# A change to a kernel

A Trainium2 kernel in raw Bass. Each change is traced through the code before it is run; then its result is given, and at the end why.

## The kernel

This version passes the check below. Parts that the changes do not touch are left out, as marked.

~~~python
def gnn_program(nc, x, src, dst, edge_weight, W, W1, b1, gamma, beta, W2, b2, out):
    from contextlib import ExitStack
    import concourse.bass as bass
    from concourse import mybir
    F32, F32R, I32 = mybir.dt.float32, mybir.dt.float32r, mybir.dt.int32
    ALU = mybir.AluOpType
    ACT = mybir.ActivationFunctionType
    P = 128
    N, D = x.shape
    E = src.shape[0]
    HID = W1.shape[1]
    KB = D // P
    MB = HID // P
    EPS = 1e-5
    QUAD = 4
    COLS = -(-E // (P * QUAD)) * QUAD
    GROUPS = COLS // QUAD
    FULL_EDGE_ROWS = E // COLS
    LAST_EDGES = E - FULL_EDGE_ROWS * COLS
    assert FULL_EDGE_ROWS == P - 1
    DUMP_ROWS = P * QUAD
    AHEAD = 4
    ROWS = 4
    CHUNK = P * ROWS
    FULL_CHUNKS = N // CHUNK
    TAIL_NODES = N - FULL_CHUNKS * CHUNK
    TAIL_ROWS = 3
    TAIL_P = TAIL_NODES // TAIL_ROWS
    assert TAIL_P * TAIL_ROWS == TAIL_NODES and TAIL_P <= P and TAIL_P % 16 == 0
    CHUNKS = FULL_CHUNKS + 1
    assert CHUNKS == 2 * GROUPS
    ZERO_PIECES = 40
    ZERO_LEN = N * D // ZERO_PIECES // P
    assert ZERO_PIECES * P * ZERO_LEN == N * D and ZERO_LEN >= DUMP_ROWS * D // P and ZERO_PIECES + AHEAD + 1 <= GROUPS
    COPY_PIECES = 10
    COPY_PARTS = 400
    assert N * D % (COPY_PIECES * COPY_PARTS) == 0
    x1_table = nc.dram_tensor("x1_table", (N + DUMP_ROWS, D), F32, kind="Internal").ap()
    agg_table = nc.dram_tensor("agg_table", (N + DUMP_ROWS, D), F32, kind="Internal").ap()
    def full_chunks(table):
        return table[0:FULL_CHUNKS * CHUNK, :].rearrange("(c p j) d -> c p (j d)", p=P, j=ROWS)
    def tail_chunk(table):
        return table[FULL_CHUNKS * CHUNK:N, :].rearrange("(p j) d -> p (j d)", j=TAIL_ROWS)
    with ExitStack() as ctx:
        def sb(name, shape, dt=F32):
            return ctx.enter_context(nc.sbuf_tensor(name, shape, dt))
        def sem(name):
            return ctx.enter_context(nc.semaphore(name))
# ... lines 49 to 53 left out
        before = sb("before", [P, P])
        gather_ids = [sb(f"gather_ids{i}", [P, COLS], I32) for i in range(2)]
        target_ids = [sb(f"target_ids{i}", [P, COLS], I32) for i in range(2)]
        dump_ids = sb("dump_ids", [P, COLS], I32)
        weights = sb("weights", [P, COLS])
        edge_info = [sb(f"edge_info{i}", [P, GROUPS, 3 * QUAD]) for i in range(2)]
        info_now = [sb(f"info_now{s}", [P, 3 * QUAD]) for s in range(AHEAD)]
        gather_now = [sb(f"gather_now{s}", [P, QUAD], I32) for s in range(AHEAD)]
        scatter_now = [sb(f"scatter_now{s}", [P, QUAD], I32) for s in range(AHEAD)]
        row_norm = [sb(f"row_norm{s}", [P, 2, QUAD]) for s in range(2)]
        row_stats = sb("row_stats", [P, QUAD, 6])
# ... lines 65 to 74 left out
        w_rows = sb("w_rows", [P, KB, D])
        wT_hi = sb("wT_hi", [P, KB, D], F32R)
        wT_lo = sb("wT_lo", [P, KB, D], F32R)
        w1_f = sb("w1_f", [P, KB, HID])
        w1_hi = sb("w1_hi", [P, KB, HID], F32R)
        w1_lo = sb("w1_lo", [P, KB, HID], F32R)
        w2_f = sb("w2_f", [P, MB, D])
        w2_hl = sb("w2_hl", [P, MB, 2, D], F32R)
        b2_bc = sb("b2_bc", [P, D])
        hid_vec = sb("hid_vec", [P, 3, MB])
        b1_v, gamma_v, beta_v = (hid_vec[:, i, :] for i in range(3))
        gram0 = sb("gram0", [P, 2 * D])
        gram_sum = sb("gram_sum", [P, D])
        gram1 = sb("gram1", [P, D + P])
        mu_row = sb("mu_row", [P, D])
        mu_col = sb("mu_col", [P, KB])
        cov = [sb(f"cov{k}", [P, D]) for k in range(KB)]
        w1_cov = w2_f[:, :, :].rearrange("p m d -> p (m d)").rearrange("p (k n) -> p k n", k=KB)
        bn_scale = sb("bn_scale", [P, MB])
        bn_std = sb("bn_std", [P, MB])
        bn_bias = sb("bn_bias", [P, MB])
        bn_mean = sb("bn_mean", [P, MB])
        def carve(arena, start, *shape):
            size = 1
            for n in shape:
                size *= n
            names = "abc"[:len(shape)]
            flat = arena[:, start:start + size]
            tile = flat.rearrange(f"p ({' '.join(names)}) -> p {' '.join(names)}", **dict(zip(names, shape))) if len(shape) > 1 else flat
            return tile, start + size
        def carve_all(arena, *shapes):
            tiles, at = [], 0
            for shape in shapes:
                tile, at = carve(arena, at, *shape)
                tiles.append(tile)
            return tiles
        ARENA = 9728
        ARENA_R = 11264
        arena = sb("arena", [P, ARENA])
        arena_r = sb("arena_r", [P, ARENA_R], F32R)
        LOADS = 4
        x1_in = [sb(f"x1_in{s}", [P, ROWS, D]) for s in range(LOADS)]
        edge_tiles = carve_all(arena, *[(QUAD, D)] * (AHEAD + 4), *[(QUAD * P,)] * 3)
        gathered_rows = edge_tiles[0:AHEAD]
        normed = edge_tiles[AHEAD:AHEAD + 2]
        message = edge_tiles[AHEAD + 2:AHEAD + 4]
        targets_sb = edge_tiles[AHEAD + 4:AHEAD + 6]
        same0, same1, rows_hi0, rows_hi1, rows_lo0, rows_lo1, summed_hi, summed_lo, same_before0, same_before1 = carve_all(
            arena_r, *[(QUAD, QUAD * P)] * 2, *[(QUAD, D)] * 4, *[(KB, QUAD * P)] * 2, *[(QUAD, P)] * 2)
        rows_hi, rows_lo, same_before = [rows_hi0, rows_hi1], [rows_lo0, rows_lo1], [same_before0, same_before1]
        same = [same0, same1]
        same_diagonal = [arena_r[:, s * QUAD * QUAD * P:][:, 0:QUAD * (QUAD + 1) * P].rearrange(
            "p (a x) -> p a x", a=QUAD)[:, :, 0:P] for s in range(2)]
        node_tiles = carve_all(arena, *[(ROWS, D)] * (LOADS + 4), *[(CHUNK,)] * 2)
        agg_in = node_tiles[0:LOADS]
        relu_ln = node_tiles[LOADS:LOADS + 2]
        h = node_tiles[LOADS + 2:LOADS + 4]
        hid = node_tiles[LOADS + 4:LOADS + 6]
        gram_in = carve_all(arena_r, *[(ROWS, 2, D)] * 2)
        node_r = carve_all(arena_r, *[(KB, CHUNK)] * 2, *[(CHUNK,)] * 8)
        hT_hi, hT_lo = node_r[0:2]
        hid_hi, hid_lo = node_r[2:6], node_r[6:10]
        out_sb = [zeros[:, s * ROWS * D:(s + 1) * ROWS * D].rearrange("p (j d) -> p j d", j=ROWS) for s in range(2)]
        ps_a = ctx.enter_context(nc.psum_tensor("ps_a", [P, 4, 512], F32))
        ps_b = ctx.enter_context(nc.psum_tensor("ps_b", [P, 4, 512], F32))
        counts = ps_a[:, 1, 0:QUAD * 2].rearrange("p (b t) -> p b t", t=2)[:, :, 0]
        ids_blank = sem("ids_blank")
        consts_ready = sem("consts_ready")
        ids_loaded = sem("ids_loaded")
        w_loaded = sem("w_loaded")
        w12_loaded = sem("w12_loaded")
        x1_copied = [sem(f"x1_copied{s}") for s in range(2)]
# ... lines 147 to 152 left out
        pool_gate = sem("pool_gate")
        class Layer:
            def __init__(self, n):
# ... lines 156 to 158 left out
                self.gather_ids = gather_ids[1 - n]
                self.info = edge_info[n]
                self.info_ready = sem(f"info_ready_L{n}")
                self.gather_ready = sem(f"gather_ready_L{n}")
                self.gathered = [sem(f"gathered_L{n}_{s}") for s in range(AHEAD)]
                self.moments_ready = sem(f"moments_ready_L{n}")
                self.std_ready = sem(f"std_ready_L{n}")
                self.norm_ready = sem(f"norm_ready_L{n}")
# ... lines 167 to 198 left out
        w12_split = sem("w12_split")
# ... lines 200 to 216 left out
        class Turn:
            def __init__(self, i, per, base):
                self.i, self.per, self.base = i, per, base
            def __add__(self, d):
                return Turn(self.i, self.per, self.base + d)
            @property
            def n(self):
                return self.i * self.per + self.base if self.per else self.base
            def slot(self, slots):
                assert self.per % slots == 0
                return self.base % slots
            def use(self, slots):
                return self.i * (self.per // slots) + self.base // slots if self.per else self.base // slots
            def n_above(self, least):
                return self.per > 0 or self.base > least
            def below(self, end):
                return self.per > 0 or 0 <= self.base < end
        def turns(eng, total, head, tail, step, loop=None):
            for t in range(head):
                step(Turn(0, 0, t))
            passes = (total - head - tail) // AHEAD
            def body(i):
                for u in range(AHEAD):
                    step(Turn(i, AHEAD, head + u))
            if loop:
                loop(passes, body)
            else:
                with eng.Fori(0, passes) as i:
                    body(i)
            for t in range(head + passes * AHEAD, total):
                step(Turn(0, 0, t))
        assert LOADS == 4
        MAIN_PASSES = (CHUNKS - 1 - 3) // LOADS
        def shape_of(n):
            return (TAIL_P, TAIL_ROWS) if isinstance(n, int) and n == CHUNKS - 1 else (P, ROWS)
        def halves(j):
            return range(0, 2), range(2, j)
        def main_schedule(eng, step, loop=None):
            step(0, 0, 0)
            def body(i):
                for u in range(1, LOADS + 1):
                    step(LOADS * i + u, u % LOADS, i + u // LOADS)
# ... lines 259 to 265 left out
        def chunk_schedule(eng, step, single=2):
# ... lines 267 to 271 left out
        def chunk_of(table, c):
            if isinstance(c, int) and c == CHUNKS - 1:
                return tail_chunk(table)
            return full_chunks(table)[bass.ds(c, 1), :, :].rearrange("c p e -> p (c e)")
        def tile_of(tile, c):
            p, j = shape_of(c)
            return tile[0:p, 0:j, :].rearrange("p j d -> p (j d)")
        @block.sync
        def _(sp):
            sp.sem_inc(out_retired, 2)
            def pieces(table):
                return table[0:N, :].rearrange("n d -> (n d)").rearrange("(i a e) -> i a e", i=COPY_PIECES, a=COPY_PARTS)
            def copy_piece(i):
                if i >= 2:
                    sp.wait_ge(x1_copied[i % 2], 16 * (i // 2))
                sp.dma_start(pieces(x1_table)[i], pieces(x)[i]).then_inc(x1_copied[i % 2], 16)
            copy_piece(0)
            sp.wait_ge(ids_blank, 1)
            def load_edges(tile, ids):
                sp.dma_start(tile[0:FULL_EDGE_ROWS, :],
                             ids[0:FULL_EDGE_ROWS * COLS].rearrange("(p c) -> p c", c=COLS)).then_inc(ids_loaded, 16)
                sp.dma_start(tile[FULL_EDGE_ROWS:P, 0:LAST_EDGES],
                             ids[FULL_EDGE_ROWS * COLS:E].rearrange("(p c) -> p c", p=1)).then_inc(ids_loaded, 16)
            for i, ids in ((1, dst), (0, src)):
                load_edges(gather_ids[i], ids)
                load_edges(target_ids[i], ids)
            load_edges(weights, edge_weight)
            sp.dma_start(w_rows[:, :, :], W.rearrange("(b p) i -> p b i", p=P)).then_inc(w_loaded, 16)
            sp.wait_ge(consts_ready, 1)
            for table in (x1_table, agg_table):
                sp.dma_start(table[N:N + DUMP_ROWS, :].rearrange("(p j) d -> p (j d)", p=P),
                             zeros[:, 0:QUAD * D]).then_inc(dump_zeroed, 16)
            for i in range(1, COPY_PIECES):
                copy_piece(i)
            agg_pieces = agg_table[0:N, :].rearrange("n d -> (n d)").rearrange("(i p e) -> i p e", i=ZERO_PIECES, p=P)
            def zero_piece(i):
                sp.wait_ge(layers[0].normed_ready, i + AHEAD + 2)
                sp.dma_start(agg_pieces[bass.ds(i, 1), :, :].rearrange("i p e -> p (i e)"), zeros[:, :]).then_inc(agg_zeroed, 16)
            def load_w1():
                sp.dma_start(w1_f[:, :, :], W1.rearrange("(k p) n -> p k n", p=P)).then_inc(w12_loaded, 16)
            def load_w2():
                sp.dma_start(w2_f[:, :, :], W2.rearrange("(m p) n -> p m n", p=P)).then_inc(w12_loaded, 16)
            def load_vectors():
                sp.dma_start(b2_bc[:, :], b2.rearrange("(a n) -> a n", a=1).to_broadcast([P, D])).then_inc(w12_loaded, 16)
                with nc.allow_non_contiguous_dma(reason="three vectors of HID values, once"):
                    for i, v in enumerate((b1, gamma, beta)):
                        sp.dma_start(hid_vec[:, i, :], v.rearrange("(m p) -> p m", p=P)).then_inc(w12_loaded, 16)
            BETWEEN = ZERO_PIECES // 4
            for part, load in enumerate((load_w1, load_w2, load_vectors, None)):
                with sp.Fori(part * BETWEEN, (part + 1) * BETWEEN) as i:
                    zero_piece(i)
                if load:
                    load()
            sp.wait_ge(layers[0].retired, GROUPS + AHEAD)
            def load_stats(c, s, k):
                sp.wait_ge(stats_taken, c + 1)
                sp.dma_start(tile_of(x1_in[s], c), chunk_of(x1_table, c)).then_inc(stats_loaded[s], 16)
            chunk_schedule(sp, load_stats)
            sp.wait_ge(stats_taken, CHUNKS + 2)
            def load_gram_x(t):
                s = t.slot(LOADS)
                sp.dma_start(tile_of(x1_in[s], t.n), chunk_of(x1_table, t.n)).then_inc(gram_x_loaded[s], 16)
            def load_gram_agg(t):
                s = t.slot(LOADS)
                sp.dma_start(tile_of(agg_in[s], t.n), chunk_of(agg_table, t.n)).then_inc(gram_a_loaded[s], 16)
            def load_gram(t):
                if t.n_above(LOADS - 1):
                    sp.wait_ge(gram_h, t.n + 1)
                    load_gram_x(t)
                load_gram_agg(t)
# ... lines 342 to 346 left out
            def load_main(n, s):
                sp.dma_start(tile_of(x1_in[s], n), chunk_of(x1_table, n)).then_inc(main_loaded[s], 16)
                sp.dma_start(tile_of(agg_in[s], n), chunk_of(agg_table, n)).then_inc(main_loaded[s], 16)
# ... lines 350 to 359 left out
            STORE_PASSES = (CHUNKS - LOADS - 1) // LOADS
# ... lines 361 to 365 left out
        @block.gpsimd
        def _(pool):
            dump_pattern = [[0, GROUPS], [1, QUAD]]
            for t in (dump_ids, target_ids[0], target_ids[1]):
                pool.iota(t[:, :], pattern=dump_pattern, base=N, channel_multiplier=QUAD)
            pool.memset(gather_ids[0][:, :], 0)
            pool.memset(gather_ids[1][:, :], 0)
            pool.memset(weights[:, :], 0.0).then_inc(ids_blank, 1)
            pool.memset(zeros[:, :], 0.0).then_inc(consts_ready, 1)
            pool.memset(node_moments[:, :, :, :], 1.0)
            pool.memset(eps_col[:, :], EPS)
            pool.memset(ident[:, :], 0.0)
            pool.memset(ones[:, :], 1.0).then_inc(consts_ready, 1)
            pool.wait_ge(consts_ready, 2)
            pool.affine_select(out=ident[:, :], in_=ident[:, :], compare_op=ALU.not_equal, fill=1.0,
                               base=0, pattern=[[-1, P]], channel_multiplier=1)
            pool.affine_select(out=before[:, :], in_=ones[:, :], compare_op=ALU.is_gt, fill=0.0,
                               base=0, pattern=[[1, P]], channel_multiplier=-1).then_inc(consts_ready, 1)
            for l in layers:
                pool.sem_inc(l.retired, AHEAD)
            def gather(l, t):
                s = t.slot(AHEAD)
                for a in range(QUAD):
                    pool.indirect_dma_start(gathered_rows[s][:, a, :], None, l.gather_from,
                                            bass.IndirectOffsetOnAxis(ap=gather_now[s][:, a:a + 1], axis=0)
                                            ).then_inc(l.gathered[s], 16)
            def scatter(l, t):
                for a in range(QUAD):
                    pool.indirect_dma_start(l.scatter_to,
                                            bass.IndirectOffsetOnAxis(ap=scatter_now[t.slot(AHEAD)][:, a:a + 1], axis=0),
                                            message[t.slot(2)][:, a, :], None, compute_op=ALU.add
                                            ).then_inc(l.scattered[t.slot(2)], 16)
            def gather_next(l, t):
                pool.wait_ge(l.gather_ready, t.n + 1)
                pool.wait_ge(l.normed_ready, t.n - AHEAD + 1)
                pool.sem_inc(pool_gate, 1)
                gather(l, t)
            def step(l, t):
                pool.wait_ge(l.scatter_ready, t.n + 3)
                pool.wait_ge(l.message_ready, t.n + 3)
                pool.sem_inc(pool_gate, 1)
                scatter(l, t)
                if (t + (AHEAD + 1)).below(GROUPS):
                    gather_next(l, t + (AHEAD + 1))
                pool.wait_ge(l.scattered[t.slot(2)], (t.use(2) + 1) * (16 * QUAD))
                pool.sem_inc(l.retired, 1)
            for l in layers:
                for g in range(AHEAD):
                    pool.wait_ge(l.gather_ready, g + 1)
                    gather(l, Turn(0, 0, g))
                gather_next(l, Turn(0, 0, AHEAD))
                if l.n == 0:
                    for s in range(2):
                        pool.wait_ge(x1_copied[s], 16 * COPY_PIECES // 2)
                    pool.wait_ge(dump_zeroed, 32)
                else:
                    pool.wait_ge(agg_zeroed, 16 * ZERO_PIECES)
                turns(pool, GROUPS, 2, AHEAD + 1, lambda t: step(l, t))
        @block.scalar
        def _(act):
            act.wait_ge(wT_done, 1)
            act.activation(wT_hi[:, :, :].rearrange("p k o -> p (k o)"), ps_a[:, 0, 0:KB * D], ACT.Copy).then_inc(wT_ready, 1)
            for l in layers:
                act.sem_inc(l.message_ready, 2)
# ... lines 430 to 436 left out
            def std(l, t):
                s = t.slot(2)
                act.wait_ge(l.moments_ready, t.n + 1)
                act.activation(row_std[s][:, :], row_moments[s][:, :, 1], ACT.Sqrt, bias=eps_col[:, :]).then_inc(l.std_ready, 1)
            def norm(l, t):
# ... lines 442 to 445 left out
                if l.n == 1:
                    act.wait_ge(l.message_done, t.n + 1)
                for a in range(QUAD):
                    ins = act.activation(normed[s][:, a, :], gathered_rows[t.slot(AHEAD)][:, a, :], ACT.Relu,
                                         scale=row_norm[s][:, 0, a:a + 1], bias=row_norm[s][:, 1, a:a + 1])
                ins.then_inc(l.normed_ready, 1)
            def weigh(l, t):
                s = t.slot(2)
                act.wait_ge(l.normed_ready, t.n + 1)
                for a in range(QUAD):
                    act.activation(rows_hi[s][:, a, :], normed[s][:, a, :], ACT.Copy,
                                   scale=info_now[t.slot(AHEAD)][:, QUAD + a:QUAD + a + 1]).then_inc(l.rows_hi_ready, 1)
# ... lines 458 to 467 left out
            def edges(l, t):
                if (t + 1).below(GROUPS):
                    take_targets(l, t + 1)
                if (t + -1).below(GROUPS):
                    take_message(l, t + -1)
                if (t + 2).below(GROUPS):
                    std(l, t + 2)
                if l.n == 0 and t.below(GROUPS):
                    take_sums(l, t)
                if l.n == 0 and (t + 1).below(GROUPS):
                    weigh(l, t + 1)
                if (t + 2).below(GROUPS):
                    norm(l, t + 2)
            for l in layers:
                edges(l, Turn(0, 0, -2))
                edges(l, Turn(0, 0, -1))
                turns(act, GROUPS + 1, 1, 3, lambda t: edges(l, t))
            act.wait_ge(stats_done, CHUNKS)
            act.activation(node_std[:, :, :], node_moments[:, :, :, 1], ACT.Sqrt, bias=eps_col[:, :]).then_inc(node_std_ready, 1)
            def relu_norm(c, s, load):
                p, j = shape_of(c)
                for r in range(j):
                    ins = act.activation(relu_ln[s][0:p, r, :], x1_in[load][0:p, r, :], ACT.Relu,
                                         scale=norm_now[s][0:p, 0, r:r + 1], bias=norm_now[s][0:p, 1, r:r + 1])
                return ins
# ... lines 493 to 542 left out
        def _(dve):
            class Chain:
                def __init__(self):
                    self.before, self.n = 0, 0
                def then(self, ins):
                    self.n += 1
                    ins.then_inc(dve_step, 1)
                    return self.n
                def wait(self, number=None):
                    dve.wait_ge(dve_step, self.before + (self.n if number is None else number))
            chain = Chain()
            def looped(count, per, body):
                start = chain.before + chain.n
                with dve.Fori(0, count) as i:
                    chain.before, chain.n = i * per + start, 0
                    body(i)
                    assert chain.n == per, chain.n
                chain.before, chain.n = start + count * per, 0
            dve.wait_ge(ids_loaded, 16 * 10)
            for n in range(2):
                view = lambda t: t[:, :].rearrange("p (g a) -> p g a", a=QUAD)
                chain.then(dve.tensor_copy(edge_info[n][:, :, 0:QUAD], view(target_ids[n])))
                chain.then(dve.tensor_copy(edge_info[n][:, :, QUAD:2 * QUAD], view(weights)))
                chain.then(dve.tensor_copy(edge_info[n][:, :, 2 * QUAD:3 * QUAD], view(dump_ids)))
                chain.wait()
                dve.tensor_tensor(edge_info[n][:, :, 2 * QUAD:3 * QUAD], edge_info[n][:, :, 2 * QUAD:3 * QUAD],
                                  edge_info[n][:, :, 0:QUAD], ALU.subtract).then_inc(info_built, 1)
            dve.wait_ge(info_built, 2)
            def pick_gather(l, t):
                dve.tensor_copy(gather_now[t.slot(AHEAD)][:, :],
                                l.gather_ids[:, bass.ds(t.n * QUAD, QUAD)]).then_inc(l.gather_ready, 1)
            def pick_info(l, t):
                if t.n_above(1):
                    dve.wait_ge(l.scatter_ready, t.n + -1)
                dve.tensor_copy(info_now[t.slot(AHEAD)][:, :],
                                l.info[:, bass.ds(t.n, 1), :].rearrange("p g i -> p (g i)")).then_inc(l.info_ready, 1)
            def row_statistics(l, t):
                dve.wait_ge(l.gathered[t.slot(AHEAD)], (t.use(AHEAD) + 1) * (16 * QUAD))
                for a in range(QUAD):
                    ins = dve.bn_stats(row_stats[:, a, :], gathered_rows[t.slot(AHEAD)][:, a, :])
                return chain.then(ins)
            def row_aggregates(l, t, number):
                chain.wait(number)
                if (t + AHEAD).below(GROUPS):
                    pick_gather(l, t + AHEAD)
                for a in range(QUAD):
                    ins = dve.bn_aggr(row_moments[t.slot(2)][:, a, :], row_stats[:, a, :])
                ins.then_inc(l.moments_ready, 1)
# ... lines 591 to 648 left out
            def keep_aggregates(c, s, number):
                p, j = shape_of(c)
                chain.wait(number)
                dve.tensor_copy(node_moments[0:p, bass.ds(c, 1), 0:j, :].rearrange("p c j t -> p (c j t)"),
                                chunk_moments[s][0:p, 0:j, :].rearrange("p j t -> p (j t)")).then_inc(stats_done, 1)
            def edge_step(l, t):
                here, next1, next2 = (u.below(GROUPS) for u in (t, t + 1, t + 2))
                sums, nodes = here and l.n == 0, here and l.n == 1
                if (t + 3).below(GROUPS):
                    pick_info(l, t + 3)
                if next2:
                    rows = row_statistics(l, t + 2)
                if nodes:
                    nodes0 = node_statistics(t.n * 2, 0, t.n)
                if next1 and l.n == 0:
                    compare(l, t + 1)
                if next2:
                    row_aggregates(l, t + 2, rows)
                if next1 and l.n == 1:
                    compare(l, t + 1)
                if nodes:
                    nodes0 = node_aggregates(t.n * 2, 0, nodes0)
                if next1:
                    compare_before(l, t + 1)
                if nodes:
                    nodes1 = node_statistics(t.n * 2 + 1, 1, t.n)
                if sums:
                    sums_low(l, t, 0)
                if next2:
                    rstd = row_rstd(l, t + 2)
                if nodes:
                    keep_aggregates(t.n * 2, 0, nodes0)
                if sums:
                    sums_low(l, t, 1)
                if here:
                    moved = dump_shift(l, t)
                if nodes:
                    nodes1 = node_aggregates(t.n * 2 + 1, 1, nodes1)
                if next2:
                    row_shift(l, t + 2, rstd)
                if here:
                    scatter_rows(l, t, moved)
                if l.n == 0 and next1:
                    weigh_low(l, t + 1)
                if nodes:
                    keep_aggregates(t.n * 2 + 1, 1, nodes1)
# ... lines 695 to 703 left out
            dve.tensor_tensor(wT_lo[:, :, :].rearrange("p k o -> p (k o)"), ps_a[:, 0, 0:KB * D],
                              wT_hi[:, :, :].rearrange("p k o -> p (k o)").bitcast(F32), ALU.subtract).then_inc(wT_ready, 1)
            EDGE = 3
            NODE = 4
            for l in layers:
                for g in range(AHEAD):
                    pick_gather(l, Turn(0, 0, g))
                if l.n == 1:
                    dve.wait_ge(layers[0].scatter_ready, GROUPS + 2)
                pick_info(l, Turn(0, 0, 0))
                if l.n == 1:
                    dve.wait_ge(w12_loaded, 16 * 6)
                    chain.then(dve.tensor_copy(w1_hi[:, :, :], w1_f[:, :, :]))
                    chain.then(dve.tensor_copy(w2_hl[:, :, 0, :], w2_f[:, :, :]))
                    chain.wait()
                    dve.tensor_tensor(w1_lo[:, :, :], w1_f[:, :, :], w1_hi[:, :, :].bitcast(F32), ALU.subtract)
                    dve.tensor_tensor(w2_hl[:, :, 1, :], w2_f[:, :, :], w2_hl[:, :, 0, :].bitcast(F32),
                                      ALU.subtract).then_inc(w12_split, 1)
                    dve.wait_ge(layers[0].retired, GROUPS + AHEAD)
                edge_step(l, Turn(0, 0, -2))
                edge_step(l, Turn(0, 0, -1))
                turns(dve, GROUPS, 1, AHEAD + 2, lambda t: edge_step(l, t),
                      loop=lambda passes, body: looped(passes, AHEAD * (EDGE + NODE * l.n), body))
            dve.wait_ge(node_std_ready, 1)
            chain.then(dve.reciprocal(node_rstd[:, :, :], node_std[:, :, :]))
            chain.wait()
            chain.then(dve.scalar_tensor_tensor(node_shift[:, :, :], node_moments[:, :, :, 0], -1.0, node_rstd[:, :, :],
                                                ALU.mult, ALU.mult))
            chain.wait()
            def pick_norm(c, s):
                dve.tensor_copy(norm_now[s][:, 0, :], node_rstd[:, bass.ds(c, 1), :].rearrange("p c j -> p (c j)"))
                dve.tensor_copy(norm_now[s][:, 1, :], node_shift[:, bass.ds(c, 1), :].rearrange("p c j -> p (c j)")).then_inc(norm_picked, 1)
# ... lines 736 to 904 left out
            def edges(l, t):
                if l.n == 0:
                    sum_rows(l, t)
                else:
                    count(l, t)
                    sum_messages(l, t)
                if (t + 2).below(GROUPS):
                    spread(l, t + 2)
                if l.n == 0:
                    count(l, t)
                    multiply(l, t)
# ... lines 916 to 1010 left out
def kernel(x, src, dst, edge_weight, L0_gnn_W, L1_gnn_W1, L1_gnn_b1, L1_gnn_gamma, L1_gnn_beta, L1_gnn_W2, L1_gnn_b2):
# ... lines 1012 to 1019 left out
    aps = {name: nc.dram_tensor(f"in_{name}", arrays[f"in_{name}"].shape,
                                mybir.dt.from_np(arrays[f"in_{name}"].dtype), kind="ExternalInput").ap()
           for name in given}
    out = nc.dram_tensor("out", arrays["in_x"].shape, mybir.dt.float32, kind="ExternalOutput").ap()
# ... lines 1024 to 1027 left out
~~~

## The check

Each version is built for the chip and then run in the instruction-level simulator with its race detector on. The run must end, and the outputs must be finite and agree with the reference within bounds. A version can fail by a data race, a semaphore race, a deadlock, NaN or inf, wrong values, a read of memory that it has not written, or a refusal by the build. The simulator fills memory that was never written with NaN and refuses most reads of bytes that still belong to an earlier tile. The race detector takes semaphore waits and drains, with what follows from them, as order. Queue order serves between TensorE's matmuls and transposes, except in the row-tile case below; on another engine it does not order a compute instruction's write after an earlier compute instruction's read, whatever the distance. It also counts as data races, when nothing orders them, two engines on one PSUM bank and 32-partition quadrant, reads included; two matmuls from different row tiles of one tiling mode into one bank and quadrant; and two Pool instructions in which different Q7 cores both read or both write the same 16 partitions, the cores being counted from each operand's start partition. A wait on an engine's compute instruction covers its earlier compute instructions. Most reads of SBUF or PSUM bytes last written under another tensor's name are refused, padding included.

## Change 1, to the kernel above

~~~diff
--- before.py
+++ after.py
@@ -18,8 +18,12 @@
     FULL_EDGE_ROWS = E // COLS
     LAST_EDGES = E - FULL_EDGE_ROWS * COLS
     assert FULL_EDGE_ROWS == P - 1
+    EVEN_ROWS = FULL_EDGE_ROWS // 16 * 16
+    LOAD_PARTS = 16 * 3
     DUMP_ROWS = P * QUAD
     AHEAD = 4
+    RING = (20, 8)
+    LEAD = (22, 8)
     ROWS = 4
     CHUNK = P * ROWS
     FULL_CHUNKS = N // CHUNK
@@ -58,7 +62,6 @@
         weights = sb("weights", [P, COLS])
         edge_info = [sb(f"edge_info{i}", [P, GROUPS, 3 * QUAD]) for i in range(2)]
         info_now = [sb(f"info_now{s}", [P, 3 * QUAD]) for s in range(AHEAD)]
-        gather_now = [sb(f"gather_now{s}", [P, QUAD], I32) for s in range(AHEAD)]
         scatter_now = [sb(f"scatter_now{s}", [P, QUAD], I32) for s in range(AHEAD)]
         row_norm = [sb(f"row_norm{s}", [P, 2, QUAD]) for s in range(2)]
         row_stats = sb("row_stats", [P, QUAD, 6])
@@ -75,21 +78,10 @@
         w_rows = sb("w_rows", [P, KB, D])
         wT_hi = sb("wT_hi", [P, KB, D], F32R)
         wT_lo = sb("wT_lo", [P, KB, D], F32R)
-        w1_f = sb("w1_f", [P, KB, HID])
-        w1_hi = sb("w1_hi", [P, KB, HID], F32R)
-        w1_lo = sb("w1_lo", [P, KB, HID], F32R)
-        w2_f = sb("w2_f", [P, MB, D])
-        w2_hl = sb("w2_hl", [P, MB, 2, D], F32R)
         b2_bc = sb("b2_bc", [P, D])
         hid_vec = sb("hid_vec", [P, 3, MB])
         b1_v, gamma_v, beta_v = (hid_vec[:, i, :] for i in range(3))
-        gram0 = sb("gram0", [P, 2 * D])
-        gram_sum = sb("gram_sum", [P, D])
-        gram1 = sb("gram1", [P, D + P])
-        mu_row = sb("mu_row", [P, D])
         mu_col = sb("mu_col", [P, KB])
-        cov = [sb(f"cov{k}", [P, D]) for k in range(KB)]
-        w1_cov = w2_f[:, :, :].rearrange("p m d -> p (m d)").rearrange("p (k n) -> p k n", k=KB)
         bn_scale = sb("bn_scale", [P, MB])
         bn_std = sb("bn_std", [P, MB])
         bn_bias = sb("bn_bias", [P, MB])
@@ -98,49 +90,65 @@
             size = 1
             for n in shape:
                 size *= n
-            names = "abc"[:len(shape)]
+            names = "abcd"[:len(shape)]
             flat = arena[:, start:start + size]
             tile = flat.rearrange(f"p ({' '.join(names)}) -> p {' '.join(names)}", **dict(zip(names, shape))) if len(shape) > 1 else flat
             return tile, start + size
-        def carve_all(arena, *shapes):
-            tiles, at = [], 0
-            for shape in shapes:
-                tile, at = carve(arena, at, *shape)
-                tiles.append(tile)
-            return tiles
-        ARENA = 9728
-        ARENA_R = 11264
-        arena = sb("arena", [P, ARENA])
-        arena_r = sb("arena_r", [P, ARENA_R], F32R)
+        SLOT = QUAD * D
+        SLOTS = RING[0] + 5
+        arena = sb("arena", [P, SLOTS * SLOT])
+        WEIGHTS_R = 2 * KB * HID + 2 * MB * D
+        arena_r = sb("arena_r", [P, 2 * WEIGHTS_R], F32R)
         LOADS = 4
-        x1_in = [sb(f"x1_in{s}", [P, ROWS, D]) for s in range(LOADS)]
-        edge_tiles = carve_all(arena, *[(QUAD, D)] * (AHEAD + 4), *[(QUAD * P,)] * 3)
-        gathered_rows = edge_tiles[0:AHEAD]
-        normed = edge_tiles[AHEAD:AHEAD + 2]
-        message = edge_tiles[AHEAD + 2:AHEAD + 4]
-        targets_sb = edge_tiles[AHEAD + 4:AHEAD + 6]
-        same0, same1, rows_hi0, rows_hi1, rows_lo0, rows_lo1, summed_hi, summed_lo, same_before0, same_before1 = carve_all(
-            arena_r, *[(QUAD, QUAD * P)] * 2, *[(QUAD, D)] * 4, *[(KB, QUAD * P)] * 2, *[(QUAD, P)] * 2)
-        rows_hi, rows_lo, same_before = [rows_hi0, rows_hi1], [rows_lo0, rows_lo1], [same_before0, same_before1]
-        same = [same0, same1]
-        same_diagonal = [arena_r[:, s * QUAD * QUAD * P:][:, 0:QUAD * (QUAD + 1) * P].rearrange(
+        ring = [carve(arena, s * SLOT, QUAD, D)[0] for s in range(RING[0])]
+        EDGE_AT = RING[0] * SLOT
+        normed = [carve(arena, EDGE_AT + s * SLOT, QUAD, D)[0] for s in range(2)]
+        message = [carve(arena, EDGE_AT + (2 + s) * SLOT, QUAD, D)[0] for s in range(2)]
+        targets_sb = [carve(arena, EDGE_AT + 4 * SLOT + s * QUAD * P, QUAD * P)[0] for s in range(2)]
+        work_r = WEIGHTS_R
+        same = [carve(arena_r, work_r + s * QUAD * QUAD * P, QUAD, QUAD * P)[0] for s in range(2)]
+        same_diagonal = [arena_r[:, work_r + s * QUAD * QUAD * P:][:, 0:QUAD * (QUAD + 1) * P].rearrange(
             "p (a x) -> p a x", a=QUAD)[:, :, 0:P] for s in range(2)]
-        node_tiles = carve_all(arena, *[(ROWS, D)] * (LOADS + 4), *[(CHUNK,)] * 2)
-        agg_in = node_tiles[0:LOADS]
-        relu_ln = node_tiles[LOADS:LOADS + 2]
-        h = node_tiles[LOADS + 2:LOADS + 4]
-        hid = node_tiles[LOADS + 4:LOADS + 6]
-        gram_in = carve_all(arena_r, *[(ROWS, 2, D)] * 2)
-        node_r = carve_all(arena_r, *[(KB, CHUNK)] * 2, *[(CHUNK,)] * 8)
-        hT_hi, hT_lo = node_r[0:2]
-        hid_hi, hid_lo = node_r[2:6], node_r[6:10]
+        before_at = work_r + 2 * QUAD * QUAD * P
+        same_before = [carve(arena_r, before_at + s * QUAD * P, QUAD, P)[0] for s in range(2)]
+        sums_at = before_at + 2 * QUAD * P
+        summed_hi, summed_lo = (carve(arena_r, sums_at + s * KB * QUAD * P, KB, QUAD * P)[0] for s in range(2))
+        assert sums_at + 2 * KB * QUAD * P + SLOT <= 2 * WEIGHTS_R and 3 * SLOT <= WEIGHTS_R
+        rows_hi = [carve(arena_r, at, QUAD, D)[0] for at in (sums_at + 2 * KB * QUAD * P, 0)]
+        rows_lo = [carve(arena_r, at, QUAD, D)[0] for at in (SLOT, 2 * SLOT)]
+        assert RING[1] <= 8 and RING[0] >= 19 and ROWS * D == SLOT
+        agg_in = [carve(arena, s * SLOT, ROWS, D)[0] for s in range(LOADS)]
+        relu_ln = [carve(arena, (4 + s) * SLOT, ROWS, D)[0] for s in range(2)]
+        h = [carve(arena, (6 + s) * SLOT, ROWS, D)[0] for s in range(2)]
+        x1_in = [carve(arena, (8 + s) * SLOT, ROWS, D)[0] for s in range(LOADS)]
+        w1_f = carve(arena, 12 * SLOT, KB, HID)[0]
+        w2_f = carve(arena, 14 * SLOT, MB, D)[0]
+        w1_cov = carve(arena, 14 * SLOT, KB, HID)[0]
+        hid = [carve(arena, 16 * SLOT + s * CHUNK, CHUNK)[0] for s in range(2)]
+        gram0, bn_at = carve(arena, 17 * SLOT, 2 * D)
+        gram1, bn_at = carve(arena, bn_at, D + P)
+        gram_sum, bn_at = carve(arena, bn_at, D)
+        mu_row, bn_at = carve(arena, bn_at, D)
+        cov = [carve(arena, bn_at + k * D, D)[0] for k in range(KB)]
+        assert bn_at + KB * D <= RING[0] * SLOT
+        w1_hi = carve(arena_r, 0, KB, HID)[0]
+        w1_lo = carve(arena_r, KB * HID, KB, HID)[0]
+        w2_hl = carve(arena_r, 2 * KB * HID, MB, 2, D)[0]
+        gram_in = [carve(arena_r, work_r + s * ROWS * 2 * D, ROWS, 2, D)[0] for s in range(2)]
+        node_r = [carve(arena_r, work_r + s * KB * CHUNK, KB, CHUNK)[0] for s in range(2)]
+        hid_at = work_r + 2 * KB * CHUNK
+        hT_hi, hT_lo = node_r
+        hid_hi = [carve(arena_r, hid_at + m * CHUNK, CHUNK)[0] for m in range(4)]
+        hid_lo = [carve(arena_r, hid_at + (4 + m) * CHUNK, CHUNK)[0] for m in range(4)]
         out_sb = [zeros[:, s * ROWS * D:(s + 1) * ROWS * D].rearrange("p (j d) -> p j d", j=ROWS) for s in range(2)]
         ps_a = ctx.enter_context(nc.psum_tensor("ps_a", [P, 4, 512], F32))
         ps_b = ctx.enter_context(nc.psum_tensor("ps_b", [P, 4, 512], F32))
         counts = ps_a[:, 1, 0:QUAD * 2].rearrange("p (b t) -> p b t", t=2)[:, :, 0]
         ids_blank = sem("ids_blank")
         consts_ready = sem("consts_ready")
-        ids_loaded = sem("ids_loaded")
+        dst_loaded = sem("dst_loaded")
+        src_loaded = sem("src_loaded")
+        info_loaded = sem("info_loaded")
         w_loaded = sem("w_loaded")
         w12_loaded = sem("w12_loaded")
         x1_copied = [sem(f"x1_copied{s}") for s in range(2)]
@@ -159,8 +167,9 @@
                 self.gather_ids = gather_ids[1 - n]
                 self.info = edge_info[n]
                 self.info_ready = sem(f"info_ready_L{n}")
-                self.gather_ready = sem(f"gather_ready_L{n}")
-                self.gathered = [sem(f"gathered_L{n}_{s}") for s in range(AHEAD)]
+                self.ring = RING[n]
+                self.lead = LEAD[n]
+                self.gathered = [sem(f"gathered_L{n}_{s}") for s in range(RING[n])]
                 self.moments_ready = sem(f"moments_ready_L{n}")
                 self.std_ready = sem(f"std_ready_L{n}")
                 self.norm_ready = sem(f"norm_ready_L{n}")
@@ -231,19 +240,19 @@
                 return self.per > 0 or self.base > least
             def below(self, end):
                 return self.per > 0 or 0 <= self.base < end
-        def turns(eng, total, head, tail, step, loop=None):
+        def turns(eng, total, head, tail, step, loop=None, per=AHEAD):
             for t in range(head):
                 step(Turn(0, 0, t))
-            passes = (total - head - tail) // AHEAD
+            passes = (total - head - tail) // per
             def body(i):
-                for u in range(AHEAD):
-                    step(Turn(i, AHEAD, head + u))
+                for u in range(per):
+                    step(Turn(i, per, head + u))
             if loop:
                 loop(passes, body)
             else:
                 with eng.Fori(0, passes) as i:
                     body(i)
-            for t in range(head + passes * AHEAD, total):
+            for t in range(head + passes * per, total):
                 step(Turn(0, 0, t))
         assert LOADS == 4
         MAIN_PASSES = (CHUNKS - 1 - 3) // LOADS
@@ -286,22 +295,12 @@
                     sp.wait_ge(x1_copied[i % 2], 16 * (i // 2))
                 sp.dma_start(pieces(x1_table)[i], pieces(x)[i]).then_inc(x1_copied[i % 2], 16)
             copy_piece(0)
-            sp.wait_ge(ids_blank, 1)
-            def load_edges(tile, ids):
-                sp.dma_start(tile[0:FULL_EDGE_ROWS, :],
-                             ids[0:FULL_EDGE_ROWS * COLS].rearrange("(p c) -> p c", c=COLS)).then_inc(ids_loaded, 16)
-                sp.dma_start(tile[FULL_EDGE_ROWS:P, 0:LAST_EDGES],
-                             ids[FULL_EDGE_ROWS * COLS:E].rearrange("(p c) -> p c", p=1)).then_inc(ids_loaded, 16)
-            for i, ids in ((1, dst), (0, src)):
-                load_edges(gather_ids[i], ids)
-                load_edges(target_ids[i], ids)
-            load_edges(weights, edge_weight)
-            sp.dma_start(w_rows[:, :, :], W.rearrange("(b p) i -> p b i", p=P)).then_inc(w_loaded, 16)
+            copy_piece(1)
             sp.wait_ge(consts_ready, 1)
             for table in (x1_table, agg_table):
                 sp.dma_start(table[N:N + DUMP_ROWS, :].rearrange("(p j) d -> p (j d)", p=P),
                              zeros[:, 0:QUAD * D]).then_inc(dump_zeroed, 16)
-            for i in range(1, COPY_PIECES):
+            for i in range(2, COPY_PIECES):
                 copy_piece(i)
             agg_pieces = agg_table[0:N, :].rearrange("n d -> (n d)").rearrange("(i p e) -> i p e", i=ZERO_PIECES, p=P)
             def zero_piece(i):
@@ -316,13 +315,12 @@
                 with nc.allow_non_contiguous_dma(reason="three vectors of HID values, once"):
                     for i, v in enumerate((b1, gamma, beta)):
                         sp.dma_start(hid_vec[:, i, :], v.rearrange("(m p) -> p m", p=P)).then_inc(w12_loaded, 16)
-            BETWEEN = ZERO_PIECES // 4
-            for part, load in enumerate((load_w1, load_w2, load_vectors, None)):
-                with sp.Fori(part * BETWEEN, (part + 1) * BETWEEN) as i:
-                    zero_piece(i)
-                if load:
-                    load()
+            with sp.Fori(0, ZERO_PIECES) as i:
+                zero_piece(i)
+            load_vectors()
             sp.wait_ge(layers[0].retired, GROUPS + AHEAD)
+            load_w1()
+            load_w2()
             def load_stats(c, s, k):
                 sp.wait_ge(stats_taken, c + 1)
                 sp.dma_start(tile_of(x1_in[s], c), chunk_of(x1_table, c)).then_inc(stats_loaded[s], 16)
@@ -366,11 +364,12 @@
         @block.gpsimd
         def _(pool):
             dump_pattern = [[0, GROUPS], [1, QUAD]]
-            for t in (dump_ids, target_ids[0], target_ids[1]):
+            pool.memset(gather_ids[1][:, :], 0).then_inc(ids_blank, 1)
+            for t in (dump_ids, target_ids[0]):
                 pool.iota(t[:, :], pattern=dump_pattern, base=N, channel_multiplier=QUAD)
-            pool.memset(gather_ids[0][:, :], 0)
-            pool.memset(gather_ids[1][:, :], 0)
             pool.memset(weights[:, :], 0.0).then_inc(ids_blank, 1)
+            pool.iota(target_ids[1][:, :], pattern=dump_pattern, base=N, channel_multiplier=QUAD)
+            pool.memset(gather_ids[0][:, :], 0).then_inc(ids_blank, 1)
             pool.memset(zeros[:, :], 0.0).then_inc(consts_ready, 1)
             pool.memset(node_moments[:, :, :, :], 1.0)
             pool.memset(eps_col[:, :], EPS)
@@ -383,46 +382,60 @@
                                base=0, pattern=[[1, P]], channel_multiplier=-1).then_inc(consts_ready, 1)
             for l in layers:
                 pool.sem_inc(l.retired, AHEAD)
-            def gather(l, t):
-                s = t.slot(AHEAD)
-                for a in range(QUAD):
-                    pool.indirect_dma_start(gathered_rows[s][:, a, :], None, l.gather_from,
-                                            bass.IndirectOffsetOnAxis(ap=gather_now[s][:, a:a + 1], axis=0)
-                                            ).then_inc(l.gathered[s], 16)
+            def gather(l, op):
+                g, a = op // QUAD, op % QUAD
+                if a == 0 and g >= l.ring:
+                    pool.wait_ge(l.normed_ready, g - l.ring + 1)
+                    pool.sem_inc(pool_gate, 1)
+                pool.indirect_dma_start(ring[g % l.ring][:, a, :], None, l.gather_from,
+                                        bass.IndirectOffsetOnAxis(ap=l.gather_ids[:, op:op + 1], axis=0)
+                                        ).then_inc(l.gathered[g % l.ring], 16)
             def scatter(l, t):
+                pool.wait_ge(l.scatter_ready, t + 3)
+                pool.wait_ge(l.message_ready, t + 3)
+                pool.sem_inc(pool_gate, 1)
                 for a in range(QUAD):
                     pool.indirect_dma_start(l.scatter_to,
-                                            bass.IndirectOffsetOnAxis(ap=scatter_now[t.slot(AHEAD)][:, a:a + 1], axis=0),
-                                            message[t.slot(2)][:, a, :], None, compute_op=ALU.add
-                                            ).then_inc(l.scattered[t.slot(2)], 16)
-            def gather_next(l, t):
-                pool.wait_ge(l.gather_ready, t.n + 1)
-                pool.wait_ge(l.normed_ready, t.n - AHEAD + 1)
-                pool.sem_inc(pool_gate, 1)
-                gather(l, t)
-            def step(l, t):
-                pool.wait_ge(l.scatter_ready, t.n + 3)
-                pool.wait_ge(l.message_ready, t.n + 3)
-                pool.sem_inc(pool_gate, 1)
-                scatter(l, t)
-                if (t + (AHEAD + 1)).below(GROUPS):
-                    gather_next(l, t + (AHEAD + 1))
-                pool.wait_ge(l.scattered[t.slot(2)], (t.use(2) + 1) * (16 * QUAD))
-                pool.sem_inc(l.retired, 1)
+                                            bass.IndirectOffsetOnAxis(ap=scatter_now[t % AHEAD][:, a:a + 1], axis=0),
+                                            message[t % 2][:, a, :], None, compute_op=ALU.add
+                                            ).then_inc(l.scattered[t % 2], 16)
+            def gathers_before(l, t):
+                return QUAD * l.lead + t * QUAD * (GROUPS - l.lead) // (GROUPS - 1)
+            pool.wait_ge(ids_blank, 3)
+            pool.wait_ge(dst_loaded, LOAD_PARTS)
             for l in layers:
-                for g in range(AHEAD):
-                    pool.wait_ge(l.gather_ready, g + 1)
-                    gather(l, Turn(0, 0, g))
-                gather_next(l, Turn(0, 0, AHEAD))
+                if l.n == 1:
+                    pool.wait_ge(src_loaded, LOAD_PARTS)
+                for op in range(QUAD * l.lead):
+                    gather(l, op)
                 if l.n == 0:
                     for s in range(2):
                         pool.wait_ge(x1_copied[s], 16 * COPY_PIECES // 2)
                     pool.wait_ge(dump_zeroed, 32)
                 else:
                     pool.wait_ge(agg_zeroed, 16 * ZERO_PIECES)
-                turns(pool, GROUPS, 2, AHEAD + 1, lambda t: step(l, t))
+                for t in range(GROUPS):
+                    scatter(l, t)
+                    if t < GROUPS - 1:
+                        for op in range(gathers_before(l, t), gathers_before(l, t + 1)):
+                            gather(l, op)
+                    pool.wait_ge(l.scattered[t % 2], (t // 2 + 1) * (16 * QUAD))
+                    pool.sem_inc(l.retired, 1)
         @block.scalar
         def _(act):
+            def load_edges(tile, ids, loaded):
+                for p0, p1, cols in ((0, EVEN_ROWS, COLS), (EVEN_ROWS, FULL_EDGE_ROWS, COLS), (FULL_EDGE_ROWS, P, LAST_EDGES)):
+                    act.dma_start(tile[p0:p1, 0:cols], ids[p0 * COLS:p0 * COLS + (p1 - p0) * cols].rearrange(
+                        "(p c) -> p c", c=cols)).then_inc(loaded, 16)
+            act.wait_ge(ids_blank, 1)
+            load_edges(gather_ids[1], dst, dst_loaded)
+            act.wait_ge(ids_blank, 2)
+            load_edges(target_ids[0], src, info_loaded)
+            load_edges(weights, edge_weight, info_loaded)
+            act.dma_start(w_rows[:, :, :], W.rearrange("(b p) i -> p b i", p=P)).then_inc(w_loaded, 16)
+            act.wait_ge(ids_blank, 3)
+            load_edges(target_ids[1], dst, info_loaded)
+            load_edges(gather_ids[0], src, src_loaded)
             act.wait_ge(wT_done, 1)
             act.activation(wT_hi[:, :, :].rearrange("p k o -> p (k o)"), ps_a[:, 0, 0:KB * D], ACT.Copy).then_inc(wT_ready, 1)
             for l in layers:
@@ -446,7 +459,7 @@
                 if l.n == 1:
                     act.wait_ge(l.message_done, t.n + 1)
                 for a in range(QUAD):
-                    ins = act.activation(normed[s][:, a, :], gathered_rows[t.slot(AHEAD)][:, a, :], ACT.Relu,
+                    ins = act.activation(normed[s][:, a, :], ring[t.slot(l.ring)][:, a, :], ACT.Relu,
                                          scale=row_norm[s][:, 0, a:a + 1], bias=row_norm[s][:, 1, a:a + 1])
                 ins.then_inc(l.normed_ready, 1)
             def weigh(l, t):
@@ -481,7 +494,7 @@
             for l in layers:
                 edges(l, Turn(0, 0, -2))
                 edges(l, Turn(0, 0, -1))
-                turns(act, GROUPS + 1, 1, 3, lambda t: edges(l, t))
+                turns(act, GROUPS + 1, 1, 3, lambda t: edges(l, t), per=l.ring)
             act.wait_ge(stats_done, CHUNKS)
             act.activation(node_std[:, :, :], node_moments[:, :, :, 1], ACT.Sqrt, bias=eps_col[:, :]).then_inc(node_std_ready, 1)
             def relu_norm(c, s, load):
@@ -558,7 +571,8 @@
                     body(i)
                     assert chain.n == per, chain.n
                 chain.before, chain.n = start + count * per, 0
-            dve.wait_ge(ids_loaded, 16 * 10)
+            dve.wait_ge(ids_blank, 3)
+            dve.wait_ge(info_loaded, 3 * LOAD_PARTS)
             for n in range(2):
                 view = lambda t: t[:, :].rearrange("p (g a) -> p g a", a=QUAD)
                 chain.then(dve.tensor_copy(edge_info[n][:, :, 0:QUAD], view(target_ids[n])))
@@ -568,23 +582,18 @@
                 dve.tensor_tensor(edge_info[n][:, :, 2 * QUAD:3 * QUAD], edge_info[n][:, :, 2 * QUAD:3 * QUAD],
                                   edge_info[n][:, :, 0:QUAD], ALU.subtract).then_inc(info_built, 1)
             dve.wait_ge(info_built, 2)
-            def pick_gather(l, t):
-                dve.tensor_copy(gather_now[t.slot(AHEAD)][:, :],
-                                l.gather_ids[:, bass.ds(t.n * QUAD, QUAD)]).then_inc(l.gather_ready, 1)
             def pick_info(l, t):
                 if t.n_above(1):
                     dve.wait_ge(l.scatter_ready, t.n + -1)
                 dve.tensor_copy(info_now[t.slot(AHEAD)][:, :],
                                 l.info[:, bass.ds(t.n, 1), :].rearrange("p g i -> p (g i)")).then_inc(l.info_ready, 1)
             def row_statistics(l, t):
-                dve.wait_ge(l.gathered[t.slot(AHEAD)], (t.use(AHEAD) + 1) * (16 * QUAD))
+                dve.wait_ge(l.gathered[t.slot(l.ring)], (t.use(l.ring) + 1) * (16 * QUAD))
                 for a in range(QUAD):
-                    ins = dve.bn_stats(row_stats[:, a, :], gathered_rows[t.slot(AHEAD)][:, a, :])
+                    ins = dve.bn_stats(row_stats[:, a, :], ring[t.slot(l.ring)][:, a, :])
                 return chain.then(ins)
             def row_aggregates(l, t, number):
                 chain.wait(number)
-                if (t + AHEAD).below(GROUPS):
-                    pick_gather(l, t + AHEAD)
                 for a in range(QUAD):
                     ins = dve.bn_aggr(row_moments[t.slot(2)][:, a, :], row_stats[:, a, :])
                 ins.then_inc(l.moments_ready, 1)
@@ -706,24 +715,32 @@
             EDGE = 3
             NODE = 4
             for l in layers:
-                for g in range(AHEAD):
-                    pick_gather(l, Turn(0, 0, g))
                 if l.n == 1:
                     dve.wait_ge(layers[0].scatter_ready, GROUPS + 2)
                 pick_info(l, Turn(0, 0, 0))
                 if l.n == 1:
-                    dve.wait_ge(w12_loaded, 16 * 6)
-                    chain.then(dve.tensor_copy(w1_hi[:, :, :], w1_f[:, :, :]))
-                    chain.then(dve.tensor_copy(w2_hl[:, :, 0, :], w2_f[:, :, :]))
-                    chain.wait()
-                    dve.tensor_tensor(w1_lo[:, :, :], w1_f[:, :, :], w1_hi[:, :, :].bitcast(F32), ALU.subtract)
-                    dve.tensor_tensor(w2_hl[:, :, 1, :], w2_f[:, :, :], w2_hl[:, :, 0, :].bitcast(F32),
-                                      ALU.subtract).then_inc(w12_split, 1)
                     dve.wait_ge(layers[0].retired, GROUPS + AHEAD)
                 edge_step(l, Turn(0, 0, -2))
                 edge_step(l, Turn(0, 0, -1))
-                turns(dve, GROUPS, 1, AHEAD + 2, lambda t: edge_step(l, t),
-                      loop=lambda passes, body: looped(passes, AHEAD * (EDGE + NODE * l.n), body))
+                SPLIT_AT = 8
+                first = (1, SPLIT_AT)[l.n]
+                for t in range(first):
+                    edge_step(l, Turn(0, 0, t))
+                if l.n == 1:
+                    dve.wait_ge(w12_loaded, 16 * 6)
+                    chain.then(dve.tensor_copy(w1_hi, w1_f))
+                    chain.then(dve.tensor_copy(w2_hl[:, :, 0, :], w2_f))
+                    chain.wait()
+                    dve.tensor_tensor(w1_lo, w1_f, w1_hi.bitcast(F32), ALU.subtract)
+                    dve.tensor_tensor(w2_hl[:, :, 1, :], w2_f, w2_hl[:, :, 0, :].bitcast(F32),
+                                      ALU.subtract).then_inc(w12_split, 1)
+                passes = (GROUPS - first - (AHEAD + 2)) // l.ring
+                def edge_pass(i):
+                    for u in range(l.ring):
+                        edge_step(l, Turn(i, l.ring, first + u))
+                looped(passes, l.ring * (EDGE + NODE * l.n), edge_pass)
+                for t in range(first + passes * l.ring, GROUPS):
+                    edge_step(l, Turn(0, 0, t))
             dve.wait_ge(node_std_ready, 1)
             chain.then(dve.reciprocal(node_rstd[:, :, :], node_std[:, :, :]))
             chain.wait()
~~~

### Trace

1. The hunks, in diff order:
   - Constants: `EVEN_ROWS`, `LOAD_PARTS = 48`, `RING = (20, 8)`, `LEAD = (22, 8)`.
   - SBUF: `gather_now` goes. `w1_*`, `w2_*`, `gram*`, `cov`, `mu_row` and `x1_in` move into `arena` (25 slots) or `arena_r` (2·`WEIGHTS_R`).
   - Semaphores: `dst_loaded`, `src_loaded` and `info_loaded` replace `ids_loaded`. `gathered` becomes one per ring slot, and `gather_ready` goes.
   - `turns`: gains `per`.
   - SP: edge loads leave, and `load_w1`/`load_w2` come after layer 0 retires.
   - Pool: blanks are reordered; gathers read `gather_ids` directly, paced by `gathers_before`, in a flat loop.
   - ACT: issues the edge loads; norm reads `ring`.
   - DVE: `pick_gather` goes, the weight split moves to after turn 7 of layer 1, and loops run by `l.ring`.

2. Sizes. The old `ARENA = 9728` equals 8·QUAD·D + 3·512, so D = 256, KB = 2 and SLOT = 1024. N and E are not printed; the asserts fit N = 50000 and E = 25000 (CHUNKS 98, GROUPS 49, COLS 196). The printed assert forces GROUPS ≥ 45 in any case. HID is not printed either. `w1_f` and `w2_f` are spaced two slots apart, which matches HID = 1024. Then `WEIGHTS_R` = 4096 + 4096 = 8192, `sums_at` = 8192 + 4096 + 1024 = 13312, and the assert asks 13312 + 2048 + 1024 = 16384 ≤ 16384. That holds exactly.

3. Space. New arenas take 102400 + 65536 = 167936 bytes per partition. The removed items total 38912 + 45056 + 16384 + 49152 + 7680 + 64 = 157248, so growth is 10688 bytes. The other printed tiles add about 28 KB (`zeros` is 10000). Some declarations are left out, so the total cannot be formed exactly. The visible part, about 195.7 KB, leaves some 17 KB below the roughly 208 KiB that the Trainium skill's SBUF page calls usable.

4. Can the blanks race with the loads? `gather_ids[1]` gives `ids_blank` 1; `dump_ids`, `target_ids[0]` and `weights` precede 2; `target_ids[1]` and `gather_ids[0]` precede 3. ACT waits for 1, 2 and 3 before the matching loads. Each `load_edges` is three DMAs, 48 in total: rows 0–111, 112–126 and row 127 with 108 columns. Every wait is on a full total (48, or 3·48 for `info_loaded`). `dve.wait_ge(ids_blank, 3)` covers `dump_ids`. No race here.

5. Does sharing the arena overwrite live rows? `w1_f`/`w2_f` (slots 12–15) and `x1_in` (8–11) are loaded after `sp.wait_ge(layers[0].retired, GROUPS + AHEAD)`. Pool posts the last of those only after the waits for the last scatter, which lie behind all reads of layer 0's ring. Layer 1 uses ring slots 0–7, under `assert RING[1] <= 8`. The split writes `arena_r` from 0, over `rows_hi[1]` and `rows_lo`; `weigh` and `weigh_low` run for `l.n == 0` only, and DVE waits for layer 0's `retired` first. `sum_messages` is left out, so its operands are not checked.

6. Loop arithmetic. In DVE layer 0, `first` = 1 and passes = (49−1−6)//20 = 2, covering turns 1–40, then 41–48 unrolled. In layer 1, `first` = 8 and passes = 35//8 = 4, covering 8–39. ACT has (50−4)//20 = 2 and 46//8 = 5 passes. The periods 20 and 8 divide by 2, 4 and the ring, so `slot` asserts pass. `use(20)` for turn 20 gives 1, hence a wait for 128: correct.

7. Does a ring-full wait block Pool before the scatters? In layer 0 the lead is 22 groups against 20 slots. `gather` waits `normed_ready` 1 for g = 20 and 2 for g = 21. Norms 0 and 1 run in ACT turns −2 and −1, and no printed line there asks for a scatter. At step 0, op 88 (g = 22) waits for norm 2, in ACT turn 0, where `take_message(-1)` is skipped. This direction stays loose because the gathers advance only 2.25 ops per step.

8. The opposite question: are gathers issued early enough for the scatter that follows? Before `scatter(l, t)`, Pool has issued exactly `gathers_before(l, t)` ops. What does that scatter need? It waits `l.message_ready, t + 3`, and ACT seeds that semaphore with 2, so message t must be done. ACT makes it in `edges(t + 1)` through `take_message(l, t + -1)`, after `edges(t)`, which calls `std(l, t + 2)`. That one executes `act.wait_ge(l.moments_ready, t.n + 1)` for group t+2. `moments_ready` comes from `row_aggregates(t + 2)`, after `row_statistics(t + 2)`, which executes `dve.wait_ge(l.gathered[...], (t.use(l.ring) + 1) * (16 * QUAD))`. Thus all four gathers of group t+2 must land first: 4·(t+3) ops. The increments inside `take_message` and `scatter_rows` are left out, but the call order of `edges` and `edge_step` puts both functions behind group t+2.

9. Layer 0 by number, `88 + t*4*27//48`:
   - t = 0: 88 issued, 12 needed.
   - t = 20: 88 + 45 = 133 issued, 92 needed.
   - t = 43: 88 + 96 = 184 issued, 184 needed. Just enough.
   - t = 44: 88 + 99 = 187 issued, 4·47 = 188 needed.

   Op 187 is the fourth gather of group 46. Pool would issue it only after `scatter(l, 44)`, in the range from `gathers_before(44)` to `gathers_before(45)` = 88 + 101 = 189.

10. Could DVE get past it? Group 46 has slot 6 and use 2, so the wait is for 192 on `gathered_L0_6`; only 64 + 64 + 48 = 176 can arrive. In `edge_step(44)`, `next2` is true since 46 < 49, so DVE stops there, before `scatter_rows(l, 44)`. ACT stops in `edges(44)` at `std(46)`, before `edges(45)` makes message 44. Pool stops at `scatter(44)`. Each waits on the next: Pool for ACT, ACT for DVE, DVE for Pool. The old Pool `step` had issued gathers through t+4 before scatter t.

11. Does this hang on the guess GROUPS = 49? At t = GROUPS−3 every gather, 4·GROUPS, is needed, while `gathers_before` yields about 4·GROUPS − 8·(GROUPS − lead)/(GROUPS − 1). With GROUPS ≥ 45 that falls short by at least four ops for lead 22. The shortage holds for any admissible size.

12. Weighing. The arena reuse, the loads and the ring waits close on printed lines. What remains unseen is HID, the exact space and the left-out bodies. The pacing fault does not depend on schedule: late in layer 0, near group 44, Pool should wait for a message that depends on a gather it has not issued. The forecast is a deadlock.

Verdict before the run: it deadlocks (chance of passing: 3 in 100).

### Result

The version deadlocked.

~~~text
DeadlockException: Deadlock detected!
simulate(): machine quiescent with 16 timeline(s) still parked — deadlock:
  core 0 I-10170: parked on SemWait { wait: SyncWait { sync_type: semaphore, id: 151, ant_name: Some("sums_lo_ready_L0"), wait_mode: sem_ge_reg, wait_value: None, wait_reg: Some("PE_tmp_10167") }, receive_overhead_ns: 12 }
  core 0 I-1718: parked on SemWait { wait: SyncWait { sync_type: semaphore, id: 148, ant_name: Some("scatter_ready_L0"), wait_mode: sem_ge_imm, wait_value: Some(47), wait_reg: None }, receive_overhead_ns: 8 }
  core 0 I-4118: parked on SemWait { wait: SyncWait { sync_type: semaphore, id: 137, ant_name: Some("moments_ready_L0"), wait_mode: sem_ge_imm, wait_value: Some(47), wait_reg: None }, receive_overhead_ns: 8 }
  core 0 I-7052: parked on SemWait { wait: SyncWait { sync_type: semaphore, id: 123, ant_name: Some("gathered_L0_6"), wait_mode: sem_ge_imm, wait_value: Some(192), wait_reg: None }, receive_overhead_ns: 7 }
[cut]
~~~

## Trying a fix

Steps 8 to 10 found it. The message agrees: `scatter_ready_L0` at 47 is Pool before `scatter(l, 44)`, `moments_ready_L0` at 47 is ACT in `std` of group 46, `gathered_L0_6` at 192 is DVE, short of op 187. Layer 1's pacing shares the slip.

~~~diff
--- before.py
+++ after.py
@@ -401,5 +401,6 @@
                                             ).then_inc(l.scattered[t % 2], 16)
             def gathers_before(l, t):
-                return QUAD * l.lead + t * QUAD * (GROUPS - l.lead) // (GROUPS - 1)
+                return max(QUAD * l.lead + t * QUAD * (GROUPS - l.lead) // (GROUPS - 1),
+                           QUAD * min(t + AHEAD + 1, GROUPS))
             pool.wait_ge(ids_blank, 3)
             pool.wait_ge(dst_loaded, LOAD_PARTS)
~~~

The floor restores the original guarantee of groups through t+4 before scatter t, and covers the needed t+2 in both layers. The count stays monotone and ends at 4·GROUPS, so each gather is issued once. Rings of 20 and 8 ask only for norms of group t−4 or earlier there, so no reverse block arises. What remains is layer 1, which the run never reached: its arena reuse and left-out bodies could hide a race. Chance of passing: 85 in 100.

The patched version passed the check.

The run confirms that the floor removes the deadlock and that layer 1, which the first run never reached, passes the check in the simulator; the patched version was not run on a chip. It cures the fault in both layers, as both use `gathers_before`. It asks for groups through t+4 where t+2 would do, so the even spread is given up from t = 39 in layer 0 and t = 21 in layer 1.

## Why change 1 failed

The rule comes from the code: before `scatter(l, t)`, all gathers through group t+2, or through the last group, GROUPS − 1, where t+2 is beyond it, must be issued. What protected this before the change was the old `step`: after scatter t it called `gather_next(l, t + (AHEAD + 1))`, so groups through t+4 stood ahead of each scatter.

A chip would hang too: the Trainium skill's page on debugging hangs lists unsatisfiable semaphore waits as a cause.

The trace in hindsight. The forecast was right, and steps 8 to 10 decided it. Step 10 has one false link, "Pool for ACT": `scatter` waits `scatter_ready` first, and the message shows that wait unmet, so Pool likely waits directly on DVE; `message_ready` comes second. The cause is unchanged. Steps 2, 6 and 9 took GROUPS 49 from a guess, which the message's numbers fit. Step 8 rested partly on the left-out `take_message` and `scatter_rows`, and said so. Step 3's space doubt is settled for the build, since the version reached simulation. The patched version's pass bears out the views of steps 4 and 5 on loads and arena reuse, as far as the check sees.

To carry over. When a change paces a producer's issue over its steps by a formula, compare at the last steps what is issued before each wait with what the awaited consumer needs first, here the gathers through group t+2 before scatter t.
